# A change to a kernel

A Trainium2 kernel in raw Bass. Each change is traced through the code before it is run; then its result is given, and at the end why.

## The inputs

From the reference program:

~~~python
kernel_name = 'mk_xattn_seq_d2_seqx_r8_7bf2e2'
~~~

The reference program's inputs, by name, type and shape:

~~~text
x: float32 [4, 512, 160]
ctx_768: float32 [4, 77, 96]
L0_xattn_Wq: float32 [160, 160]
L0_xattn_Wk: float32 [96, 160]
L0_xattn_Wv: float32 [96, 160]
L0_xattn_Wq_ca: float32 [4, 160]
L0_xattn_Wk_ca: float32 [96, 160]
L0_xattn_Wv_ca: float32 [96, 160]
L0_xattn_Wout: float32 [160, 160]
L0_xattn_b_out: float32 [160]
L1_xattn_g1: float32 [160]
L1_xattn_be1: float32 [160]
L1_xattn_wq1: float32 [160, 1280]
L1_xattn_wk1: float32 [160, 1280]
L1_xattn_wv1: float32 [160, 1280]
L1_xattn_wo1: float32 [1280, 160]
L1_xattn_bo1: float32 [160]
L1_xattn_g2: float32 [160]
L1_xattn_be2: float32 [160]
L1_xattn_wq2: float32 [160, 1280]
L1_xattn_wk2: float32 [96, 1280]
L1_xattn_wv2: float32 [96, 1280]
L1_xattn_wo2: float32 [1280, 160]
L1_xattn_bo2: float32 [160]
L1_xattn_g3: float32 [160]
L1_xattn_be3: float32 [160]
L1_xattn_w_ff1: float32 [160, 1280]
L1_xattn_b_ff1: float32 [1280]
L1_xattn_w_ff2: float32 [640, 160]
L1_xattn_b_ff2: float32 [160]
~~~

## The kernel

This version passes the check below. Parts that the changes do not touch are left out, as marked.

~~~python
from contextlib import ExitStack
import numpy as np
import concourse.bass as bass
from concourse import mybir
F32 = mybir.dt.float32
F32R = mybir.dt.float32r
ALU = mybir.AluOpType
ACT = mybir.ActivationFunctionType
AX_X = mybir.AxisListType.X
B, S, D = 4, 512, 160
P = 128
QT = S // P
DT = D - P
SK, CTX = 77, 96
NCA = 4
SE = SK - NCA
H0, HD0, HP = 8, 20, 32
G = H0 * HP // P
HG = H0 // G
H1, HD = 20, 64
INNER = H1 * HD
# ... lines 22 to 29 left out
        self.sem = ctx.enter_context(nc.semaphore(name))
        self.per, self.credit, self.step = per, credit, step
    def at(self, b, k):
        return (b * self.per + (k + 1) + self.credit) * self.step
# ... lines 34 to 40 left out
        sb = lambda n, s, d=F32: ctx.enter_context(nc.sbuf_tensor(name + n, s, d))
# ... lines 42 to 44 left out
        self.hi, self.lo, self.tail = sb("y_hi", [P, S], F32R), sb("y_lo", [P, S], F32R), sb("y_tail", [3 * DT, S], F32R)
# ... lines 46 to 63 left out
class Norm:
    def __init__(self, store, i, gain, shift):
        self.before, self.gain, self.shift = i * B, gain, shift
        self.x, self.hat, self.full, self.full_tail = store.x, store.hat, store.full, store.full_tail
        self.hi, self.lo, self.tail, self.stats = store.hi, store.lo, store.tail, store.stats
# ... lines 69 to 93 left out
    def deviations(self, pool, b):
        pool.wait_ge(self.s_moments.sem, self.s_moments.at(self.before + b, QT - 1))
        pool.tensor_tensor(self.veps[:], self.moments[:, :, 1], self.eps[:], ALU.add).then_inc(self.s_veps.sem, 1)
        pool.wait_ge(self.s_veps.sem, self.s_veps.at(self.before + b, 0))
        pool.tensor_tensor(self.rstd[:], self.veps[:], self.half[:], ALU.pow).then_inc(self.s_rstd.sem, 1)
    def standardize(self, dve, b):
        dve.wait_ge(self.s_rstd.sem, self.s_rstd.at(self.before + b, 0))
        dve.wait_ge(self.s_turned.sem, self.s_turned.at(self.before + b, -1))
        for q in range(QT):
            dve.tensor_scalar(self.hat[:, q, :], self.x[:, bass.ds(b * QT + q, 1), :].rearrange("p a d -> p (a d)"),
                              self.moments[:, q, 0:1], self.rstd[:, q:q + 1], ALU.subtract, ALU.mult).then_inc(self.s_hat.sem, 1)
# ... lines 105 to 129 left out
    def round(self, act, b, operands_free):
        operands_free(act)
        hi, _, tail = self.operands(b)
        act.wait_ge(self.s_full.sem, self.s_full.at(self.before + b, 0))
        act.copy(hi[:], self.full[:]).then_inc(self.s_hi.sem, 1)
        act.wait_ge(self.s_full.sem, self.s_full.at(self.before + b, 1))
        act.copy(tail[0:DT, :], self.full_tail[:]).then_inc(self.s_hi.sem, 1)
        act.copy(tail[2 * DT:3 * DT, :], self.full_tail[:]).then_inc(self.s_hi.sem, 1)
# ... lines 138 to 140 left out
    def remainder(self, dve, b, operands_free):
        operands_free(dve)
        hi, lo, tail = self.operands(b)
        dve.wait_ge(self.s_hi.sem, self.s_hi.at(self.before + b, 0))
        dve.tensor_tensor(lo[:], self.full[:], hi[:].bitcast(F32), ALU.subtract).then_inc(self.s_lo.sem, 1)
        dve.wait_ge(self.s_hi.sem, self.s_hi.at(self.before + b, 1))
        dve.tensor_tensor(tail[DT:2 * DT, :], self.full_tail[:], tail[0:DT, :].bitcast(F32), ALU.subtract).then_inc(self.s_lo.sem, 1)
# ... lines 148 to 156 left out
    def project_tokens(self, pe, bank, w, c0, q, n=P):
# ... lines 158 to 161 left out
        return pe.matmul(bank, self.tail[:, t], w.tail[:, c], start=False, stop=True)
class Overlaid:
    def __init__(self, main, tail):
        self.main, self.tail = main, tail
class Split:
    LOADS, ROUNDED, REST = 4, 2, 2
    def __init__(self, ctx, nc, name):
        sb = lambda n, s: ctx.enter_context(nc.sbuf_tensor(name + n, s, F32R))
        self.hi, self.lo, self.tail = sb("hi", [P, INNER]), sb("lo", [P, INNER]), sb("tail", [3 * DT, INNER])
    @staticmethod
    def load(sp, w, raw, loaded):
        sp.dma_start(raw.main[:, :], w[0:P, :]).then_inc(loaded, 16)
        for r in range(3):
            sp.dma_start(raw.tail[r * DT:(r + 1) * DT, :], w[P:D, :]).then_inc(loaded, 16)
# ... lines 176 to 185 stand in the diff
    LEAD = 2
    V_BUF = (0, 1, 2, 0, 1)
# ... lines 188 to 192 left out
    def over(step, b, j, n, more, *rest):
        if j < n:
            step(b, j, *rest)
        elif more:
            step(b + 1, j - n, *rest)
    with ExitStack() as ctx:
        sb = lambda n, s, d=F32: ctx.enter_context(nc.sbuf_tensor("sa_" + n, s, d))
# ... lines 200 to 209 left out
        b_scores, b_turn, b_out, b_proj = [banks.pair(0), banks.pair(2)], banks[4:6], banks[6], banks[7]
# ... lines 211 to 229 left out
        s_o = sig("out_projected", 2, 2)
        s_bias = sig("bias_added", 1)
        s_x = sig("x_updated", 2, 2)
        def following(b, more):
            return (ln, b + 1, b + 1) if more else (next_ln, b + 1, 0)
        def wait_turned_copied(eng, b, u, e):
            s = s_evac_act if e == 1 else s_evac
            eng.wait_ge(s.sem, s.at(b, u))
        @block.tensor
        def _(pe):
# ... lines 240 to 260 left out
            def scores(b, u):
# ... lines 262 to 267 left out
                for i, (a, c) in enumerate(((0, 0), (1, 0), (0, 1))):
                    for e in range(2):
                        rows = slice(e * HD, (e + 1) * HD)
# ... lines 271 to 273 left out
            def turns(b, u):
# ... lines 275 to 277 left out
                for e in range(2):
                    if u == 0:
                        pe.wait_ge(s_x.sem, s_x.at(b, e - 2))
# ... lines 281 to 296 left out
            def project_out(q, first, end):
                for j in range(first, end):
                    last = pe.matmul(b_turn[q // 2][:, q % 2 * D:(q % 2 + 1) * D], att[:, j, q * P:(q + 1) * P],
                                     w_o[:, j, :], start=(j == 0), stop=(j == NPAIR - 1))
                return last
# ... lines 302 to 317 left out
            def batch(b, more):
                for d in range(ND):
# ... lines 320 to 325 left out
                    if d == TURN_MAIN:
                        norm.turn_main(pe, nb, ident, b_proj, lambda: pe.wait_ge(s_klo.sem, s_klo.at(b, d // 2 + 2)))
                    if d == TURN_TAIL:
                        norm.turn_tail(pe, nb, ident, b_proj, lambda: pe.wait_ge(s_klo.sem, s_klo.at(b, d // 2 + 2)))
# ... lines 330 to 346 left out
                for q in range(1, QT):
                    last = project_out(q, 0, NPAIR)
                    if q % 2 == 1:
                        last.then_inc(s_o.sem, 1)
            over_batches(pe, batch)
        @block.scalar
        def _(act):
            for s in (s_exp, s_att, s_evac_act):
                act.sem_inc(s.sem, s.credit)
            def operands_free(b):
                def wait(eng):
                    eng.wait_ge(s_k.sem, s_k.at(b, -1))
# ... lines 359 to 363 left out
            def round_k(b, j, bank=b_proj):
                act.wait_ge(s_k.sem, s_k.at(b, j))
                act.copy(k_parts[:, j % 2, 0, :], bank).then_inc(s_khi.sem, 1)
# ... lines 367 to 374 left out
            def copy_att(b, j):
                act.wait_ge(s_pv.sem, s_pv.at(b, QT * j + QT - 1))
                act.wait_ge(s_o.sem, s_o.at(b, -1))
                act.copy(att[:, j, :], b_out).then_inc(s_att.sem, 1)
            def copy_turned(b, u):
                act.wait_ge(s_turn.sem, s_turn.at(b, 2 * u + 1))
                act.wait_ge(s_pv.sem, s_pv.at(b, u - 2))
                act.copy(turned[:, u % 2, 1, :], b_turn[1]).then_inc(s_evac_act.sem, 1)
# ... lines 383 to 413 left out
        def _(dve):
            for s in (s_qlo, s_klo, s_vsb, s_evac, s_x):
                dve.sem_inc(s.sem, s.credit)
            def operands_free(b):
                def wait(eng):
                    eng.wait_ge(s_k.sem, s_k.at(b, -1))
                return wait
            def rest_q(b, j, bank=b_proj):
                dve.wait_ge(s_qhi.sem, s_qhi.at(b, j))
                dve.scalar_tensor_tensor(out=q_parts[:, j % 2, 1, :], in0=bank, scalar=SCALE1, in1=q_parts[:, j % 2, 0, :].bitcast(F32),
                                         op0=ALU.mult, op1=ALU.subtract).then_inc(s_qlo.sem, 1)
            def rest_k(b, j, bank=b_proj):
                dve.wait_ge(s_khi.sem, s_khi.at(b, j))
                dve.tensor_tensor(k_parts[:, j % 2, 1, :], bank, k_parts[:, j % 2, 0, :].bitcast(F32), ALU.subtract).then_inc(s_klo.sem, 1)
# ... lines 428 to 441 left out
            def update(b):
                for half in range(2):
                    dve.wait_ge(s_o.sem, s_o.at(b, half))
                    if half == 0:
                        dve.wait_ge(s_bias.sem, s_bias.at(b, 0))
                    xt = x[:, bass.ds(b * QT + 2 * half, 2), :].rearrange("p a d -> p (a d)")
                    dve.tensor_tensor(xt, b_turn[half][:, 0:2 * D], xt, ALU.add).then_inc(s_x.sem, 1)
# ... lines 449 to 488 left out
        def _(pool):
# ... lines 490 to 496 left out
            def add_bias(b):
                pool.wait_ge(ln.s_hat.sem, ln.s_hat.at(ln.before + b, QT - 1))
                xt = x[:, bass.ds(b * QT, QT), :]
                pool.tensor_tensor(xt, xt, bias_o[:].unsqueeze(1).broadcast_to([P, QT, D]), ALU.add).then_inc(s_bias.sem, 1)
# ... lines 501 to 503 left out
            def batch(b, more):
                for d in range(ND):
# ... lines 506 to 510 left out
                        norm.deviations(pool, nb)
                    if more and d == LN_AT + 2:
# ... lines 513 to 523 stand in the diff
        self.s_dve = ctx.enter_context(nc.semaphore("ad_turn_bank_copied_dve"))
    @staticmethod
# ... lines 526 to 546 stand in the diff
        return item[0] in ("x", "probs") and item[2] == 1
    def bank(self, banks, item):
# ... lines 549 to 553 left out
    def wait_made(self, eng, item):
        eng.wait_ge(self.s_made, self.items.index(item) + 1)
    def copied(self, item):
        return self.s_dve if Turns.by_vector(item) else self.s_act
    def wait_copied(self, eng, item):
        same = [i for i in self.items if Turns.by_vector(i) == Turns.by_vector(item)]
        eng.wait_ge(self.copied(item), same.index(item) + 1)
def adapter(nc, t, x, ident, ctx_t, banks, splits, raws, later, last, next_ln):
    w = lambda n: t["L0_xattn_" + n]
    with ExitStack() as ctx:
        sb = lambda n, s, d=F32: ctx.enter_context(nc.sbuf_tensor("ad_" + n, s, d))
        sig = lambda n, per=1, credit=0, step=1: Signal(ctx, nc, "ad_" + n, per, credit, step)
# ... lines 566 to 573 stand in the diff
        wk, wv, wk_ca, wv_ca = (sb(n, [CTX, H0, HP]) for n in ("wk", "wv", "wk_ca", "wv_ca"))
        wq_ca = sb("wq_ca", [NCA, H0, HP])
        b_o = sb("b_out", [P, D])
        expand = sb("expand", [CTX, S])
# ... lines 578 to 584 stand in the diff
        k_all = sb("k_all", [P, G, B * SK])
        k_diag = sb("k_diag", [P, 2, G, HG, SE])
        k2_diag = sb("k2_diag", [P, B, G, HG, NCA])
        v_all = sb("v_all", [SE, B, HC])
        v2_t = sb("v2_t", [P, G, B, H0, NCA])
        v2_out = sb("v2_out", [P, D])
        probs = sb("probs", [P, 2, G, HG, SE])
        turned = sb("turned", [SE, 2, G, HG * P])
        probs1 = sb("probs1", [CTX, 4, S])
        turned1 = sb("turned1", [P, HG, QT, CTX])
        hs1 = sb("hs1", [P, G, CTX])
# ... lines 596 to 602 stand in the diff
        columns = lambda c: slice(c * (INNER // B), (c + 1) * (INNER // B))
        chunks = {3 + n: divmod(n, B) for n in range(B * len(splits))}
        flat = lambda tile: tile.rearrange("p a b -> p (a b)")
        ring = Turns(ctx, nc, NU, DELTA)
# ... lines 607 to 612 stand in the diff
        s_zero_pad = ctx.enter_context(nc.semaphore("ad_pad_cleared"))
        s_rounded = sig("weights_rounded", 2)
        s_rest = sig("weights_rest", 2)
# ... lines 616 to 633 left out
        s_pv1 = sig("products1_made", G)
# ... lines 635 to 652 left out
        s_heads = sig("heads_copied")
        s_o = sig("out_projected")
        s_x = sig("x_updated")
# ... lines 656 to 658 left out
        def _(sp):
            rows = t["ctx_768"]
# ... lines 661 to 663 left out
            sp.dma_start(ident[:], t["ident"]).then_inc(s_ident, 16)
            sp.dma_start(context[:], rows.rearrange("b k c -> k b c")).then_inc(s_ctx, 16)
            sp.dma_start(tokens[:], rows[:, SE:SK, :].rearrange("b k c -> k b c")).then_inc(s_ctx, 16)
# ... lines 667 to 669 left out
            for tile, name in ((wq_ca, "Wq_ca"), (wk, "Wk"), (wk_ca, "Wk_ca"), (wv_ca, "Wv_ca"), (wv, "Wv")):
                sp.dma_start(tile[:, :, 0:HD0], by_head(w(name))).then_inc(s_w, 16)
            sp.wait_ge(s_zero, 7)
            for h in range(H0):
                sp.dma_start(wq[to(h), h // HG, :, 0:HD0], by_head(w("Wq")[h * HD0:(h + 1) * HD0, :])).then_inc(s_wq, 16)
            sp.dma_start(x[:, QT:, :], tiles[:, QT:, :]).then_inc(s_xrest, 16)
            for h in range(H0):
                sp.dma_start(wo[to(h), h // HG, :], w("Wout")[h * HD0:(h + 1) * HD0, :]).then_inc(s_wo, 16)
            sp.dma_start(b_o[:], w("b_out").unsqueeze(0).broadcast_to([P, D])).then_inc(s_wo, 16)
# ... lines 679 to 683 left out
            sp.wait_ge(s_rest.sem, s_rest.at(len(chunks) - 1, 1))
# ... lines 685 to 689 left out
        def _(pe):
            next_ln.start_tensor(pe)
            def turn_x(b, g):
                item = ("x", b, g)
                pe.wait_ge(s_pad.sem, s_pad.at(b, 0))
# ... lines 695 to 701 stand in the diff
                pe.wait_ge(s_wq, 16 * H0)
                for k in range(G):
                    ring.wait_copied(pe, ("x", b, k))
                ring.wait_free(pe, item)
                for k in range(G):
                    last = pe.matmul(ring.bank(banks, item), flat(wq[:, k, g * HG:(g + 1) * HG, :]), x_t[:, b % 2, k, :],
                                     start=(k == 0), stop=(k == G - 1))
                last.then_inc(ring.s_made, 1)
            def scores1(s):
                b, p = divmod(s, NP)
                if p == 0:
                    for g in range(G):
                        ring.wait_copied(pe, ("x", b, g))
                if s == 0:
                    pe.wait_ge(s_q1.sem, s_q1.at(0, 0))
                    pe.wait_ge(s_v2t.sem, s_v2t.at(0, G - 1))
                else:
                    pe.wait_ge(s_exp1.sem, s_exp1.at(s - 1, 1))
                for e in range(2):
                    g, j = divmod(2 * p + e, HG)
                    rows = slice(j * HP, (j + 1) * HP)
                    last = pe.matmul(banks[e][0:CTX, :], q1[rows, g, b, :], x_t[rows, b % 2, g, :], start=True, stop=True)
                last.then_inc(s_s1.sem, 1)
            def turn_probs1(s, e):
# ... lines 726 to 728 left out
                for k in range(QT):
                    last = pe.transpose(ring.bank(banks, item)[:, k * CTX:(k + 1) * CTX],
                                        probs1[:, (2 * s + e) % 4, k * P:(k + 1) * P], ident[0:CTX, 0:CTX])
                last.then_inc(ring.s_made, 1)
            def products1(b, g):
                ring.wait_copied(pe, ("probs1", b * NP + 2 * g + 1, 1))
                if b == 0 and g == 0:
                    pe.wait_ge(s_v.sem, s_v.at(0, 1))
                if b > 0 and g == 0:
# ... lines 738 to 744 stand in the diff
                pe.wait_ge(s_hs1.sem, s_hs1.at(b, 0))
                for g in range(G):
                    for k in range(G):
                        last = pe.matmul(b_token[:, g * CTX:(g + 1) * CTX], flat(wq[:, k, g * HG:(g + 1) * HG, :]), hs1[:, k, :],
                                         start=(k == 0), stop=(k == G - 1))
                last.then_inc(s_q2p.sem, 1)
            def scores2(b):
                pe.wait_ge(s_q2.sem, s_q2.at(b, 0))
                pe.wait_ge(s_k2.sem, s_k2.at(0, b))
                for g in range(G):
                    last = pe.matmul(b_token[0:CTX, g * HG * NCA:(g + 1) * HG * NCA], q2[:, g, :],
                                     k2_diag[:, b, g, :, :].rearrange("p h k -> p (h k)"), start=True, stop=True)
                last.then_inc(s_s2.sem, 1)
            def expand_probs2(b):
# ... lines 759 to 762 left out
                pe.matmul(ring.bank(banks, item)[b * HT:(b + 1) * HT, :], flat(probs2[:]), expand[:], start=True, stop=True).then_inc(ring.s_made, 1)
# ... lines 764 to 771 left out
            def scores(u):
                b, q = divmod(u, QT)
                if q == 0:
                    for g in range(G):
                        ring.wait_copied(pe, ("queries", b, g))
# ... lines 777 to 779 left out
                for g in range(G):
                    last = pe.matmul(b_small[:, g, 0:HG * SE], q_t[:, b % 2, g, q * P:(q + 1) * P],
                                     k_diag[:, b % 2, g, :, :].rearrange("p h k -> p (h k)"), start=True, stop=True)
                last.then_inc(s_s.sem, 1)
            def turn_probs(u, g):
# ... lines 785 to 787 left out
                for j in range(HG):
                    last = pe.transpose(ring.bank(banks, item)[0:SE, j * P:(j + 1) * P], probs[:, u % 2, g, j, :], ident[:])
                last.then_inc(ring.s_made, 1)
            def products(u):
# ... lines 792 to 799 stand in the diff
                        last = pe.matmul(b_out[j * HP:(j + 1) * HP, g * P:(g + 1) * P], v_all[:, b, h * HP:(h + 1) * HP],
                                         turned[:, u % 2, g, j * P:(j + 1) * P], start=True, stop=True)
                last.then_inc(s_pv.sem, 1)
# ... lines 803 to 814 stand in the diff
                last = pe.transpose(b_token[0:CTX, b * SK:(b + 1) * SK], context[:, b, :], ident[0:SK, 0:SK])
            last.then_inc(s_cturn.sem, 1)
            for g in range(G):
                turn_x(0, g)
            pe.wait_ge(s_w, 16 * N_W)
            for g in range(G):
                last = pe.matmul(b_small[:, g, 0:B * CTX], flat(wq_ca[:, g * HG:(g + 1) * HG, :]), flat(tokens[:]), start=True, stop=True)
            last.then_inc(s_q1p.sem, 1)
            pe.wait_ge(s_ct.sem, s_ct.at(0, 0))
            for g in range(G):
                cols = slice(g * HG, (g + 1) * HG)
                own_tokens = ctx_t[:, :, SE:SK]
                pe.matmul(b_s1[:, g, 0:NK], flat(wk[:, cols, :]), ctx_t[:, :, 0:SE], start=True, stop=True)
# ... lines 828 to 833 stand in the diff
                if b % 2 == 1:
                    last.then_inc(s_vp.sem, 1)
# ... lines 836 to 850 stand in the diff
                    turn_probs(u - 1, 0)
# ... lines 852 to 878 stand in the diff
            def copy_turned1(s, e):
# ... lines 880 to 882 left out
                if p % 2 == 0 and e == 0 and s > 0:
                    act.wait_ge(s_pv1.sem, s_pv1.at(b, p // 2 - 1))
                act.copy(turned1[:, (2 * p + e) % HG, :, :].rearrange("p k c -> p (k c)"), ring.bank(banks, item)[:, 0:QT * CTX]).then_inc(ring.s_act, 1)
            def exp1(s, e):
                if e == 0:
                    act.wait_ge(s_max1.sem, s_max1.at(s, 0))
                if s >= 2:
                    ring.wait_made(act, ("probs1", s - 2, e))
                i = (2 * s + e) % 4
                act.activation(probs1[:, i, :], banks[e][0:CTX, :], ACT.Exp, bias=negmax1[:, i:i + 1], accum_out=total1[:, i:i + 1]).then_inc(s_exp1.sem, 1)
# ... lines 893 to 896 left out
            def copy_turned(u):
# ... lines 898 to 900 left out
                    act.wait_ge(s_pv.sem, s_pv.at(u - 2, 0))
# ... lines 902 to 910 stand in the diff
                if b >= 2:
                    act.wait_ge(s_s.sem, s_s.at((b - 2) * QT + QT - 1, 0))
                act.activation(q_t[:, b % 2, g, :], ring.bank(banks, item), ACT.Copy, scale=SCALE0).then_inc(ring.s_act, 1)
            def copy_x(b):
                item = ("x", b, 0)
                ring.wait_made(act, item)
                if b >= 2:
                    act.wait_ge(s_s1.sem, s_s1.at((b - 2) * NP + NP - 1, 0))
                    ring.wait_made(act, ("queries", b - 2, 1))
                act.copy(x_t[:, b % 2, 0, :], ring.bank(banks, item)).then_inc(ring.s_act, 1)
            def copy_hs1(b):
                act.wait_ge(s_pv1.sem, s_pv1.at(b, 1))
                if b > 0:
                    act.wait_ge(s_q2p.sem, s_q2p.at(b - 1, 0))
                act.copy(flat(hs1[:]), b_token[:, 0:G * CTX]).then_inc(s_hs1.sem, 1)
            def copy_q2(b):
# ... lines 927 to 929 left out
                act.activation(flat(q2[:]), b_token[:, 0:G * CTX], ACT.Copy, scale=SCALE0).then_inc(s_q2.sem, 1)
            def exp2(b):
                act.wait_ge(s_sub2.sem, s_sub2.at(b, 0))
                act.activation(flat(probs2[:]), flat(probs2[:]), ACT.Exp).then_inc(s_exp2.sem, 1)
            def copy_expanded(b):
                item = ("expanded", b, 0)
                rows = slice(b * HT, (b + 1) * HT)
                ring.wait_made(act, item)
                act.copy(probs2x[rows, :], ring.bank(banks, item)[rows, :]).then_inc(ring.s_act, 1)
            act.wait_ge(s_cturn.sem, s_cturn.at(0, 0))
            act.copy(ctx_t[:].rearrange("p b k -> p (b k)"), b_token[0:CTX, 0:B * SK]).then_inc(s_ct.sem, 1)
# ... lines 941 to 946 stand in the diff
            for s in range(SLOTS):
                b, k = divmod(s, QT)
                u = s - DELTA
# ... lines 950 to 953 left out
                if 1 <= s <= NU:
                    copy_turned1(s - 1, 0)
# ... lines 956 to 962 stand in the diff
                    copy_q2(b - 1)
# ... lines 964 to 967 left out
                if s in chunks:
# ... lines 969 to 986 stand in the diff
        @block.vector
        def _(dve):
            next_ln.start_vector(dve)
            dve.memset(x_pad[:], 0.0).then_inc(s_zero_pad, 1)
# ... lines 991 to 999 stand in the diff
                ring.wait_made(dve, item)
                if b >= 2:
                    dve.wait_ge(s_s1.sem, s_s1.at((b - 2) * NP + NP - 1, 0))
                    ring.wait_made(dve, ("queries", b - 2, 1))
                dve.tensor_copy(x_t[:, b % 2, 1, :], ring.bank(banks, item)).then_inc(ring.s_dve, 1)
            def max1(s):
                i = s % 2 * 2
                dve.wait_ge(s_s1.sem, s_s1.at(s, 0))
                dve.tensor_reduce(negmax1[:, i:i + 2], b_s1[0:CTX, :, :], AX_X, ALU.max, negate=True).then_inc(s_max1.sem, 1)
# ... lines 1009 to 1012 left out
            def shift(u):
# ... lines 1014 to 1020 left out
                dve.tensor_tensor(probs[:, u % 2, :, :, :], s4, m.unsqueeze(3).broadcast_to([P, G, HG, SE]), ALU.subtract).then_inc(s_sub.sem, 1)
            def inverses(u):
                dve.wait_ge(s_exp.sem, s_exp.at(u, 0))
                dve.tensor_reduce(total[:, u % 2, :], probs[:, u % 2, :, :, :].rearrange("p g h k -> p (g h) k"), AX_X, ALU.add).then_inc(s_sum.sem, 1)
# ... lines 1025 to 1031 left out
                dve.tensor_copy(turned[:, u % 2, 1, :], ring.bank(banks, item)[0:SE, :]).then_inc(ring.s_dve, 1)
            def update(u):
# ... lines 1034 to 1040 stand in the diff
                dve.wait_ge(s_s2.sem, s_s2.at(b, 0))
                dve.tensor_reduce(top2[:], s3, AX_X, ALU.max).then_inc(s_top2.sem, 1)
# ... lines 1043 to 1045 left out
                dve.tensor_tensor(probs2[:], s3, spread(top2), ALU.subtract).then_inc(s_sub2.sem, 1)
            def finish2(b):
                dve.wait_ge(s_exp2.sem, s_exp2.at(b, 0))
                dve.tensor_reduce(total2[:], probs2[:], AX_X, ALU.add).then_inc(s_sum2.sem, 1)
# ... lines 1050 to 1053 left out
            pad_x(0)
            copy_x(0)
            dve.wait_ge(s_kp.sem, s_kp.at(0, 0))
            dve.tensor_copy(k_all[:], b_s1[:, :, 0:B * SK]).then_inc(s_ka.sem, 1)
            dve.wait_ge(s_w, 16 * N_W)
            for g in range(G):
# ... lines 1060 to 1080 stand in the diff
                    inverses1(s)
                if 0 <= u - 1 < NU:
# ... lines 1083 to 1094 stand in the diff
                if s == NU - 1:
# ... lines 1096 to 1101 stand in the diff
            for tile in (wq_ca, wk, wk_ca, wv, wv_ca, wq, wo):
                pool.memset(tile[:], 0.0).then_inc(s_zero, 1)
            each = lambda ap: ap.unsqueeze(2)
            mask = own[:, 0, 0:HG]
            def spread_keys(b):
                if b >= 2:
                    pool.wait_ge(s_s.sem, s_s.at((b - 2) * QT + QT - 1, 0))
                pool.tensor_tensor(k_diag[:, b % 2, :, :, :], each(k_all[:, :, b * SE:(b + 1) * SE]).broadcast_to([P, G, HG, SE]),
                                   mask.unsqueeze(1).unsqueeze(3).broadcast_to([P, G, HG, SE]), ALU.mult).then_inc(s_kd.sem, 1)
            def add_bias(b):
                xb = x[:, b * QT:(b + 1) * QT, :]
                pool.wait_ge(s_pad.sem, s_pad.at(b, 0))
                pool.tensor_tensor(xb, xb, b_o[:].unsqueeze(1).broadcast_to([P, QT, D]), ALU.add).then_inc(s_bias.sem, 1)
# ... lines 1115 to 1117 left out
            for b in range(B):
                c = B * SE + b * NCA
                pool.tensor_tensor(k2_diag[:, b, :, :, :], each(k_all[:, :, c:c + NCA]).broadcast_to([P, G, HG, NCA]),
                                   mask.unsqueeze(1).unsqueeze(3).broadcast_to([P, G, HG, NCA]), ALU.mult).then_inc(s_k2.sem, 1)
            for s in range(SLOTS):
                b, k = divmod(s, QT)
                u = s - DELTA
# ... lines 1125 to 1128 left out
                        pool.tensor_scalar(probs1[:, i, :], probs1[:, i, :], inverse1[:, i:i + 1], 1.0, ALU.mult, ALU.mult).then_inc(s_norm1.sem, 1)
                if 0 <= u < NU:
# ... lines 1131 to 1138 stand in the diff
                    add_bias(b)
                if s == NU - 2:
                    next_ln.deviations(pool, 0)
class Folded:
# ... lines 1143 to 1148 left out
    def __init__(self, ctx, nc):
        sb = lambda n, s, d: ctx.enter_context(nc.sbuf_tensor("fold_" + n, s, d))
        self.hi, self.lo = (sb(n, [P, B, self.CHUNKS, self.EVEN], F32R) for n in ("hi", "lo"))
        self.tail = sb("tail", [3 * DT, B, self.CHUNKS, self.EVEN], F32R)
        self.values = sb("values", [self.WIDTH, B, self.TILES, D], F32)
    def rows(self, i):
        return min(self.WIDTH, H1 * SK - self.STARTS[i])
    def pair(self, tile, j):
        at = lambda h: h // self.CH * self.EVEN + h % self.CH * SK
        first, step = at(2 * j), at(2 * j + 1) - at(2 * j)
        both = tile.rearrange("p b c k -> p b (c k)")[:, :, first:first + 2 * step]
# ... lines 1160 to 1167 left out
def crossattn(nc, block, x, x_ready, ident, ctx_t, ln, next_ln, wq_t, w_k, w_v, w_o, folded, bias_o, banks, next_w, next_parts, later):
# ... lines 1169 to 1180 left out
    with ExitStack() as ctx:
        sb = lambda n, s, d=F32: ctx.enter_context(nc.sbuf_tensor("ca_" + n, s, d))
# ... lines 1183 to 1192 left out
        raw = Overlaid(wq_t[:].rearrange("p j d -> p (j d)")[:, 0:INNER], w_k[:])
        b_main, b_tail, b_u, b_k, b_v = banks.pair(0), banks.pair(2), banks.pair(4), banks[6], banks[7]
        b_scores, b_turn, b_out = [banks.pair(0), banks.pair(2)], banks[4:6], banks[6:8]
# ... lines 1196 to 1222 left out
        s_x = sig("x_updated", 1, 2)
        s_raw, s_later = (ctx.enter_context(nc.semaphore(f"ca_{n}_loaded")) for n in ("raw", "later"))
        s_rounded = sig("next_rounded", Split.ROUNDED)
        s_rest = sig("next_rest", Split.REST)
        columns = lambda b: slice(b * (INNER // B), (b + 1) * (INNER // B))
# ... lines 1228 to 1238 left out
        def wait_turn_bank(pe, t, what):
# ... lines 1240 to 1243 left out
            else:
                t0, before = turns_of[n]
                if before in ("main", "tail"):
                    norm, nb = following(t0 // QT)
                    pe.wait_ge(norm.s_full.sem, norm.s_full.at(norm.before + nb, 0 if before == "main" else 1))
                else:
                    pe.wait_ge(s_evac.sem, s_evac.at(t0, before))
        def operands_free(b):
            def wait(eng):
                if b >= 2:
                    eng.wait_ge(s_scores.sem, s_scores.at(QT * (b - 2) + QT - 1, 1))
# ... lines 1255 to 1269 left out
        def _(pe):
# ... lines 1271 to 1278 left out
            def main(j):
# ... lines 1280 to 1284 left out
            def tail(j):
# ... lines 1286 to 1328 left out
            def products(t, g):
# ... lines 1330 to 1332 left out
                if g == 0:
                    pe.wait_ge(s_x.sem, s_x.at(t - 2, 0))
# ... lines 1335 to 1381 left out
        two = B // 2
# ... lines 1383 to 1446 left out
        def _(dve):
# ... lines 1448 to 1450 left out
            low = slice(2 * DT, 3 * DT)
# ... lines 1452 to 1471 left out
            def update(t):
                dve.wait_ge(s_pv.sem, s_pv.at(t, NG - 1))
                if t % QT == 0:
                    dve.wait_ge(s_bias.sem, s_bias.at(t // QT, 0))
                dve.tensor_tensor(x[:, t, :], b_out[t % 2][:, 0:D], x[:, t, :], ALU.add).then_inc(s_x.sem, 1)
# ... lines 1477 to 1556 left out
def feedfwd(nc, block, cross, x, ident, ln, w_1, b_1, w_2, bias_o, banks, out):
    with ExitStack() as ctx:
        sb = lambda n, s, d=F32: ctx.enter_context(nc.sbuf_tensor("ff_" + n, s, d))
# ... lines 1560 to 1562 left out
        b_gate, b_a, b_out, b_ln = banks[0:2], banks[2:4], banks[4:6], banks[6:8]
# ... lines 1564 to 1567 left out
        s_o = sig("out_projected", 2, 1)
        s_bias = sig("bias_added", 1)
        s_x = sig("x_updated", QT, QT)
# ... lines 1571 to 1675 left out
def build(nc, t, out):
    w = lambda n: t["L1_xattn_" + n]
    with ExitStack() as ctx:
        psum = ctx.enter_context(nc.psum_tensor("banks", [P, 8, 512], F32))
        banks = Banks(psum)
        keep = lambda n, s, d=F32: ctx.enter_context(nc.sbuf_tensor(n, s, d))
        x = keep("x", [P, B * QT, D])
        ident = keep("ident", [P, P])
# ... lines 1684 to 1695 left out
        with ExitStack() as early:
            wa, wc = (Split(early, nc, f"w{c}_") for c in "ac")
            w_o1 = early.enter_context(nc.sbuf_tensor("w_o1", [P, NPAIR, D], F32))
# ... lines 1699 to 1703 left out
            tail = early.enter_context(nc.sbuf_tensor("raw_tail", [3 * DT, INNER], F32))
            raws = [Overlaid(main[:].rearrange("p j d -> p (j d)")[:, 0:INNER], rest[:]) for main, rest in ((wq_t, w_k2), (w_o2, w_v2), (w_o1, tail))]
# ... lines 1706 to 1729 left out
~~~

## The check

Each version is built for the chip and then run in the instruction-level simulator with its race detector on. The run must end, and the outputs must be finite and agree with the reference within bounds. A version can fail by a data race, a semaphore race, a deadlock, NaN or inf, wrong values, a read of memory that it has not written, or a refusal by the build. The simulator fills memory that was never written with NaN and refuses most reads of bytes that still belong to an earlier tile. The race detector takes semaphore waits and drains, with what follows from them, as order. Queue order serves between TensorE's matmuls and transposes, except in the row-tile case below; on another engine it does not order a compute instruction's write after an earlier compute instruction's read, whatever the distance. It also counts as data races, when nothing orders them, two engines on one PSUM bank and 32-partition quadrant, reads included; two matmuls from different row tiles of one tiling mode into one bank and quadrant; and two Pool instructions in which different Q7 cores both read or both write the same 16 partitions, the cores being counted from each operand's start partition. A wait on an engine's compute instruction covers its earlier compute instructions. Most reads of SBUF or PSUM bytes last written under another tensor's name are refused, padding included.

## Change 1, to the kernel above

~~~diff
--- before.py
+++ after.py
@@ -176,10 +176,12 @@
     def round(self, act, raw, c, rounded):
         act.copy(self.hi[:, c], raw.main[:, c]).then_inc(rounded, 1)
         act.copy(self.tail[:, c], raw.tail[:, c]).then_inc(rounded, 1)
-    def rest(self, dve, raw, c, made):
+    def rest(self, eng, raw, c, made, first=0):
         low = slice(2 * DT, 3 * DT)
-        dve.tensor_tensor(self.lo[:, c], raw.main[:, c], self.hi[:, c].bitcast(F32), ALU.subtract).then_inc(made, 1)
-        dve.tensor_tensor(self.tail[low, c], raw.tail[low, c], self.tail[low, c].bitcast(F32), ALU.subtract).then_inc(made, 1)
+        eng.tensor_tensor(self.lo[:, c], raw.main[:, c], self.hi[:, c].bitcast(F32), ALU.subtract).then_inc(made, 1)
+        if first:
+            eng.wait_ge(made, first)
+        eng.tensor_tensor(self.tail[low, c], raw.tail[low, c], self.tail[low, c].bitcast(F32), ALU.subtract).then_inc(made, 1)
 def selfattn(nc, block, x, ident, ln, next_ln, w_q, w_k, w_v, w_o, bias_o, banks):
     NU = NPAIR * QT
     ND = NU // 2
@@ -513,11 +515,12 @@
                         add_bias(b + 1)
             over_batches(pool, batch)
         return lambda eng: eng.wait_ge(s_x.sem, s_x.at(B - 1, 1))
+OUT_LAG = 7
 class Turns:
     BANKS = (2, 3)
     def __init__(self, ctx, nc, units, delta):
         self.items = []
-        for s in range(units + delta + 3):
+        for s in range(units + OUT_LAG):
             self.items += Turns.of_slot(s, units, delta)
         self.s_made = ctx.enter_context(nc.semaphore("ad_turn_bank_filled"))
         self.s_act = ctx.enter_context(nc.semaphore("ad_turn_bank_copied_act"))
@@ -526,21 +529,19 @@
     def of_slot(s, units, delta):
         b, k = divmod(s, QT)
         u = s - delta
-        out = [("x", 0, g) for g in range(G)] if s == 0 else []
+        out = [("x", 0, g) for g in range(G)] + [("queries", 0, g) for g in range(G)] if s == 0 else []
         out += [("probs1", s - 1, e) for e in range(2)] if 1 <= s <= units else []
         out += [("probs", u - 1, g) for g in range(G)] if 1 <= u <= units else []
-        if k == 0 and b < B:
-            out += [("queries", b, 0)]
+        if k == 0 and b + 1 < B:
+            out += [("x", b + 1, g) for g in range(G)]
         if k == 1 and b + 1 < B:
-            out += [("x", b + 1, 0)]
+            out += [("queries", b + 1, 0)]
         if k == 2 and 1 <= b <= B:
             out += [("expanded", b - 1, 0)]
         if k == 2 and b == 0:
             out += [("token_outputs", 0, 0)]
-        if k == 2 and b + 1 < B:
-            out += [("x", b + 1, 1)]
-        if k == 3 and b < B:
-            out += [("queries", b, 1)]
+        if k == 3 and b + 1 < B:
+            out += [("queries", b + 1, 1)]
         return out
     @staticmethod
     def by_vector(item):
@@ -566,8 +567,9 @@
         HC = H0 * HP
         NP = H0 // 2
         NU = B * QT
-        DELTA = 4
+        DELTA = 1
         SLOTS = NU + DELTA + 3
+        HR = 5
         HT = H0 * NCA
         wq = sb("wq", [P, G, H0, HP])
         wo = sb("wo", [P, G, D])
@@ -578,7 +580,7 @@
         own = sb("own", [P, G, H0])
         context = sb("context", [SK, B, CTX])
         tokens = sb("tokens", [NCA, B, CTX])
-        x_pad = sb("x_pad", [P, 2, QT, H0, HP])
+        x_pad = sb("x_pad", [P, 3, QT, H0, HP])
         x_t = sb("x_t", [P, 2, G, S])
         q_t = sb("q_t", [P, 2, G, S])
         q1 = sb("q1", [P, G, B, CTX])
@@ -596,7 +598,7 @@
         q2 = sb("q2", [P, G, CTX])
         probs2 = sb("probs2", [CTX, H0, NCA])
         probs2x = sb("probs2x", [P, S])
-        heads = sb("heads", [P, 2, G, P])
+        heads = sb("heads", [P, HR, G, P])
         negmax1, total1, inverse1 = (sb(n, [CTX, 4]) for n in ("negmax1", "total1", "inverse1"))
         top, total, inverse = (sb(n, [P, 2, H0]) for n in ("top", "total", "inverse"))
         top2, total2, inverse2 = (sb(n, [CTX, H0]) for n in ("top2", "total2", "inverse2"))
@@ -607,6 +609,8 @@
         NK = B * SE
         b_s1, b_small, b_token, b_out = banks.pair(0), banks.pair(5), banks[7], banks[4]
         OUT = G * P
+        out_banks = {NU - 3: banks[5], NU - 2: banks[6]}
+        out_of = lambda u: out_banks.get(u, b_out)[:, OUT:OUT + D]
         s_ident, s_in, s_xrest, s_w, s_wq, s_wo, s_raw, s_later, s_last, s_ctx = (ctx.enter_context(nc.semaphore(f"ad_{n}_loaded")) for n in
             ("ident", "first_x", "other_x", "weights", "wq", "out_weights", "raw", "later", "last", "context"))
         s_zero = ctx.enter_context(nc.semaphore("ad_cleared"))
@@ -695,7 +699,7 @@
                 ring.wait_free(pe, item)
                 for q in range(QT):
                     last = pe.transpose(ring.bank(banks, item)[:, q * P:(q + 1) * P],
-                                        x_pad[:, b % 2, q, g * HG:(g + 1) * HG, :].rearrange("p h c -> p (h c)"), ident[:])
+                                        x_pad[:, b % 3, q, g * HG:(g + 1) * HG, :].rearrange("p h c -> p (h c)"), ident[:])
                 last.then_inc(ring.s_made, 1)
             def project_queries(b, g):
                 item = ("queries", b, g)
@@ -738,7 +742,7 @@
                     pe.wait_ge(s_sub2.sem, s_sub2.at(b - 1, 0))
                 for k in range(QT):
                     for j in range(HG):
-                        last = pe.matmul(b_token[j * HP:(j + 1) * HP, g * CTX:(g + 1) * CTX], x_pad[:, b % 2, k, HG * g + j, :],
+                        last = pe.matmul(b_token[j * HP:(j + 1) * HP, g * CTX:(g + 1) * CTX], x_pad[:, b % 3, k, HG * g + j, :],
                                          turned1[:, j, k, :], start=(k == 0), stop=(k == QT - 1))
                 last.then_inc(s_pv1.sem, 1)
             def project_hs1(b):
@@ -792,8 +796,8 @@
                 b = u // QT
                 for g in range(G):
                     ring.wait_copied(pe, ("probs", u, g))
-                if u > 0:
-                    pe.wait_ge(s_x.sem, s_x.at(u - 1, 0))
+                if u >= OUT_LAG - DELTA - 2:
+                    pe.wait_ge(s_x.sem, s_x.at(u - (OUT_LAG - DELTA - 2), 0))
                 for g in range(G):
                     for j in range(HG):
                         h = g * HG + j
@@ -803,12 +807,14 @@
             def project_out(u):
                 b, q = divmod(u, QT)
                 rows = slice(b * HT, (b + 1) * HT)
-                pe.wait_ge(s_heads.sem, s_heads.at(u, 0))
+                pe.wait_ge(s_heads.sem, s_heads.at(min(u + 3, NU - 1), 0))
+                if u == NU - 1:
+                    pe.wait_ge(s_x.sem, s_x.at(NU - QT, 0))
                 if q == 0:
                     ring.wait_copied(pe, ("expanded", b, 0))
                 for g in range(G):
-                    pe.matmul(b_out[:, OUT:OUT + D], heads[:, u % 2, g, :], wo[:, g, :], start=(g == 0), stop=False)
-                pe.matmul(b_out[:, OUT:OUT + D], probs2x[rows, q * P:(q + 1) * P], v2_out[rows, :], start=False, stop=True).then_inc(s_o.sem, 1)
+                    pe.matmul(out_of(u), heads[:, u % HR, g, :], wo[:, g, :], start=(g == 0), stop=False)
+                pe.matmul(out_of(u), probs2x[rows, q * P:(q + 1) * P], v2_out[rows, :], start=False, stop=True).then_inc(s_o.sem, 1)
             pe.wait_ge(s_ident, 16)
             pe.wait_ge(s_ctx, 32)
             for b in range(B):
@@ -828,6 +834,9 @@
                 pe.matmul(b_s1[:, g, NK:NK + B * NCA], flat(wk_ca[:, cols, :]), own_tokens, start=True, stop=True)
                 last = pe.matmul(b_s1[:, g, NK + B * NCA:NK + 2 * B * NCA], flat(wv_ca[:, cols, :]), own_tokens, start=True, stop=True)
             last.then_inc(s_kp.sem, 1)
+            scores1(0)
+            for g in range(G):
+                project_queries(0, g)
             for b in range(B):
                 bank = (b_out, b_token)[b // 2]
                 last = pe.matmul(bank[0:SE, b % 2 * HC:(b % 2 + 1) * HC], ctx_t[:, b, 0:SE], flat(wv[:]), start=True, stop=True)
@@ -836,15 +845,17 @@
             for s in range(SLOTS):
                 b, k = divmod(s, QT)
                 u = s - DELTA
-                if s < NU:
+                if 1 <= s < NU:
                     scores1(s)
+                if k == 3 and b < B:
+                    products1(b, 0)
                 if 1 <= s <= NU:
                     turn_probs1(s - 1, 0)
                     turn_probs1(s - 1, 1)
                 if k == 1 and 1 <= b <= B:
                     project_hs1(b - 1)
-                if 0 <= u - 3 < NU:
-                    project_out(u - 3)
+                if 0 <= s - OUT_LAG < NU - 3:
+                    project_out(s - OUT_LAG)
                 if 0 <= u < NU:
                     scores(u)
                 if 0 <= u - 1 < NU:
@@ -852,27 +863,26 @@
                     turn_probs(u - 1, 1)
                 if 0 <= u - 2 < NU:
                     products(u - 2)
-                if k == 0 and b < B:
-                    project_queries(b, 0)
+                if k == 0 and b + 1 < B:
+                    turn_x(b + 1, 0)
+                    turn_x(b + 1, 1)
                 if k == 0 and 1 <= b <= B:
                     products1(b - 1, 1)
-                if k == 1 and b + 1 < B:
-                    turn_x(b + 1, 0)
                 if k == 1 and 1 <= b <= B:
                     scores2(b - 1)
+                if k == 1 and b + 1 < B:
+                    project_queries(b + 1, 0)
                 if k == 2 and 1 <= b <= B:
                     expand_probs2(b - 1)
                 if s == 2:
                     token_outputs()
-                if k == 2 and b + 1 < B:
-                    turn_x(b + 1, 1)
-                if k == 2 and b < B:
-                    products1(b, 0)
-                if k == 3 and b < B:
-                    project_queries(b, 1)
+                if k == 3 and b + 1 < B:
+                    project_queries(b + 1, 1)
                 if s == NU + 1:
                     pe.wait_ge(s_exp1.sem, s_exp1.at(NU - 1, 1))
                     next_ln.turn(pe, 0, ident, banks[0:2], lambda i: None)
+            for u in range(NU - 3, NU):
+                project_out(u)
         @block.scalar
         def _(act):
             next_ln.start_scalar(act)
@@ -902,9 +912,9 @@
                 act.copy(turned[:, u % 2, 0, :], ring.bank(banks, item)[0:SE, :]).then_inc(ring.s_act, 1)
             def copy_heads(u):
                 act.wait_ge(s_pv.sem, s_pv.at(u, 0))
-                if u >= 2:
-                    act.wait_ge(s_o.sem, s_o.at(u - 2, 0))
-                act.copy(flat(heads[:, u % 2, :, :]), b_out[:, 0:G * P]).then_inc(s_heads.sem, 1)
+                if u >= HR:
+                    act.wait_ge(s_o.sem, s_o.at(u - HR, 0))
+                act.copy(flat(heads[:, u % HR, :, :]), b_out[:, 0:G * P]).then_inc(s_heads.sem, 1)
             def copy_queries(b, g):
                 item = ("queries", b, g)
                 ring.wait_made(act, item)
@@ -941,6 +951,10 @@
             copy_x(0)
             act.wait_ge(s_q1p.sem, s_q1p.at(0, 0))
             act.activation(q1[:].rearrange("p g b c -> p g (b c)"), b_small[:, :, 0:B * CTX], ACT.Copy, scale=SCALE0).then_inc(s_q1.sem, 1)
+            exp1(0, 0)
+            exp1(0, 1)
+            for g in range(G):
+                copy_queries(0, g)
             for i, bank in enumerate((b_out, b_token)):
                 act.wait_ge(s_vp.sem, s_vp.at(0, i))
                 act.copy(flat(v_all[:, 2 * i:2 * i + 2, :]), bank[0:SE, 0:2 * HC]).then_inc(s_v.sem, 1)
@@ -956,7 +970,7 @@
                     copy_turned1(s - 1, 1)
                 if k == 2 and 1 <= b <= B:
                     exp2(b - 1)
-                if s < NU:
+                if 1 <= s < NU:
                     exp1(s, 0)
                     exp1(s, 1)
                 if k == 1 and 1 <= b <= B:
@@ -969,18 +983,18 @@
                     i, c = chunks[s]
                     act.wait_ge(s_raw, 16 * Split.LOADS * len(splits))
                     splits[i][1].round(act, raws[i], columns(c), s_rounded.sem)
-                if k == 0 and b < B:
-                    copy_queries(b, 0)
+                if k == 0 and b + 1 < B:
+                    copy_x(b + 1)
                 if k == 1 and b + 1 < B:
-                    copy_x(b + 1)
+                    copy_queries(b + 1, 0)
                 if k == 2 and 1 <= b <= B:
                     copy_expanded(b - 1)
                 if s == 2:
                     item = ("token_outputs", 0, 0)
                     ring.wait_made(act, item)
                     act.copy(v2_out[:], ring.bank(banks, item)[:, 0:D]).then_inc(ring.s_act, 1)
-                if k == 3 and b < B:
-                    copy_queries(b, 1)
+                if k == 3 and b + 1 < B:
+                    copy_queries(b + 1, 1)
                 if s == NU + 1:
                     act.wait_ge(s_later, 16 * len(later))
                     next_ln.scale_and_round(act, 0, banks[0:2], lambda eng: None)
@@ -991,9 +1005,9 @@
             dve.wait_ge(s_zero_pad, 1)
             dve.wait_ge(s_in, 16)
             def pad_x(b):
-                if b >= 2:
-                    dve.wait_ge(s_pv1.sem, s_pv1.at(b - 2, 1))
-                dve.tensor_copy(x_pad[:, b % 2, :, :, 0:HD0].rearrange("p q h c -> p (q h) c"),
+                if b >= 3:
+                    dve.wait_ge(s_pv1.sem, s_pv1.at(b - 3, 1))
+                dve.tensor_copy(x_pad[:, b % 3, :, :, 0:HD0].rearrange("p q h c -> p (q h) c"),
                                 x[:, b * QT:(b + 1) * QT, :].rearrange("p q (h c) -> p (q h) c", h=H0)).then_inc(s_pad.sem, 1)
             def copy_x(b):
                 item = ("x", b, 1)
@@ -1034,7 +1048,7 @@
                 dve.wait_ge(s_o.sem, s_o.at(u, 0))
                 if u % QT == 0:
                     dve.wait_ge(s_bias.sem, s_bias.at(u // QT, 0))
-                dve.tensor_tensor(x[:, u, :], b_out[:, OUT:OUT + D], x[:, u, :], ALU.add).then_inc(s_x.sem, 1)
+                dve.tensor_tensor(x[:, u, :], out_of(u), x[:, u, :], ALU.add).then_inc(s_x.sem, 1)
             s3 = b_token[0:CTX, 0:HT].rearrange("p (h k) -> p h k", h=H0)
             spread = lambda tile: tile[:].unsqueeze(2).broadcast_to([CTX, H0, NCA])
             def shift2(b):
@@ -1060,21 +1074,20 @@
                 each = b_s1[:, g, B * SK:B * SK + B * NCA].rearrange("p (b t) -> p b t", b=B)
                 dve.tensor_tensor(v2_t[:, g, :, :, :], each.unsqueeze(2).broadcast_to([P, B, H0, NCA]),
                                   own[:, g, :].unsqueeze(1).unsqueeze(3).broadcast_to([P, B, H0, NCA]), ALU.mult).then_inc(s_v2t.sem, 1)
+            max1(0)
+            dve.wait_ge(s_xrest, 16)
+            pad_x(1)
             for s in range(SLOTS):
                 b, k = divmod(s, QT)
                 u = s - DELTA
                 if k == 2 and 1 <= b <= B:
                     shift2(b - 1)
-                if s == 1:
-                    dve.wait_ge(s_xrest, 16)
-                if k == 1 and b + 1 < B:
-                    pad_x(b + 1)
-                if s < NU:
+                if 1 <= s < NU:
                     max1(s)
                 if k == 2 and 1 <= b <= B:
                     finish2(b - 1)
-                if 0 <= u - 3 < NU:
-                    update(u - 3)
+                if 0 <= s - OUT_LAG < NU - 3:
+                    update(s - OUT_LAG)
                 if 0 <= u < NU:
                     shift(u)
                 if s < NU:
@@ -1083,12 +1096,10 @@
                     copy_turned(u - 1)
                 if 0 <= u < NU:
                     inverses(u)
-                if k == 2 and b + 1 < B:
+                if k == 0 and b + 1 < B:
                     copy_x(b + 1)
-                if s in chunks:
-                    i, c = chunks[s]
-                    dve.wait_ge(s_rounded.sem, s_rounded.at(s - 3, 1))
-                    splits[i][1].rest(dve, raws[i], columns(c), s_rest.sem)
+                if k == 3 and b + 2 < B:
+                    pad_x(b + 2)
                 if s == NU - 2:
                     dve.wait_ge(s_x.sem, s_x.at(QT - 1, 0))
                     next_ln.statistics(dve, 0)
@@ -1096,6 +1107,8 @@
                     next_ln.standardize(dve, 0)
                 if s == NU + 1:
                     next_ln.remainder(dve, 0, lambda eng: None)
+            for u in range(NU - 3, NU):
+                update(u)
         @block.gpsimd
         def _(pool):
             next_ln.start_gpsimd(pool)
@@ -1131,8 +1144,13 @@
                     pr = probs[:, u % 2, :, :, :].rearrange("p g h k -> p (g h) k")
                     pool.wait_ge(s_inv.sem, s_inv.at(u, 0))
                     pool.tensor_tensor(pr, pr, inverse[:, u % 2, :].unsqueeze(2).broadcast_to([P, H0, SE]), ALU.mult).then_inc(s_norm.sem, 1)
-                if k == 2 and 1 <= b < B:
-                    spread_keys(b)
+                if s in chunks:
+                    i, c = chunks[s]
+                    pool.wait_ge(s_rounded.sem, s_rounded.at(s - 3, 1))
+                    splits[i][1].rest(pool, raws[i], columns(c), s_rest.sem, s_rest.at(s - 3, 0))
+                    pool.wait_ge(s_rest.sem, s_rest.at(s - 3, 1))
+                if k == 2 and b + 1 < B:
+                    spread_keys(b + 1)
                 if s == 3:
                     pool.wait_ge(s_wo, 16 * N_WO)
                 if k == 3 and b < B:
~~~

### Trace

1. Hunks in order.
- `Split.rest`: takes any engine and an optional wait on `made` between its two subtractions.
- `OUT_LAG = 7`; the `Turns` item list runs over 23 slots instead of 16+4+3 = 23, so the length is unchanged.
- `of_slot`: queries of batch 0 join slot 0; x of b+1 at k=0, queries of b+1 at k=1 and k=3.
- `DELTA` 4→1, so `SLOTS` = 20; `HR = 5`.
- `x_pad` gets 3 slots, `heads` 5.
- `out_banks`: u=13 to bank 5, u=14 to bank 6, the rest to bank 4.
- `turn_x`, `products1` index `b % 3`.
- `products` waits `s_x.at(u-4)`; `project_out` waits `s_heads.at(min(u+3,15))`.
- PE prologue gains `scores1(0)` and `project_queries(0,g)`; the loop is reordered; three trailing `project_out`.
- ACT: `copy_heads` uses `HR`; prologue gains `exp1(0,e)`, `copy_queries(0,g)`.
- DVE: prologue gains `max1(0)`, `pad_x(1)`; `rest` leaves; three trailing `update`.
- Pool: receives `rest`; `spread_keys(b+1)` at k=2.

2. Constants: QT=4, G=2, HG=4, HP=32, NP=4, NU=16, DT=32, NK=292. `b_s1` is banks 0 and 1, the ring is banks 2 and 3, `b_out` is bank 4, `b_small` banks 5 and 6, `b_token` bank 7.

3. Banks 0 and 1 in the prologue. Does `scores1(0)` overwrite the key projections before they are copied? DVE reads `b_s1` for `k_all`, then for `v2_t`. `scores1(0)` has `pe.wait_ge(s_v2t.sem, s_v2t.at(0, G - 1))`, and a wait on DVE's last `v2_t` product covers the earlier `k_all` copy. It also waits `s_q1`, which ACT raises after `copy_x(0)` and `s_q1p`, both fed by earlier PE work. `max1(0)` waits `s_s1.at(0,0)`, `exp1(0,0)` waits `s_max1`; DVE and ACT therefore take the banks in turn. `scores1(1)` waits `s_exp1.at(0,1)`.

4. Prologue cycle? PE: scores1(0), queries(0,0), queries(0,1), value matmuls. ACT: exp1(0,0..1), copy_queries, value copies. The ring order is x00, x01, q00, q01, probs1..., as PE issues them. Each query needs the x copies, which precede `exp1` on ACT and `max1` on DVE. `project_queries` waits `s_wq` = 128, issued by SP after `s_zero` 7 from Pool's first memsets. No cycle. The value matmul into `b_token` follows `s_ct`, waited earlier on PE.

5. Ring order within a slot. PE issues probs1, probs, x (k=0), queries 0 (k=1), expanded, token_outputs, queries 1 (k=3), matching `of_slot`. At slot 0: x(1,0), x(1,1); `turn_x(1,g)` waits `s_pad.at(1,0)`, now raised in DVE's prologue after `max1(0)`, needing nothing later on PE. ACT order: copy_turned1, copy_turned (position in hidden lines), copy_x, queries, expanded. `wait_free` itself is not printed.

6. `turned1` has four slots, index `(2p+e) % 4`. `products1(b,0)` now stands at k=3 ahead of `turn_probs1`; it waits the copy of ("probs1", 4b+1, 1), made at slot 4b+2. ACT's `copy_turned1(4b+2,0)` at slot 4b+3 waits `s_pv1.at(b,0)`, which PE raises at the head of that slot. `copy_turned1(4b+4,0)` at slot 4b+5 waits `s_pv1.at(b,-1)`, i.e. for s'=4b+4 the product (b,1) issued at slot 4b+4. Both directions are ordered and acyclic.

7. Bank 7. `products1(b,0)` waits `s_sub2.at(b-1)`, raised by `shift2` at DVE slot 4b+2, one slot earlier. `copy_hs1(b)` reads after `s_pv1.at(b,1)`; `project_hs1` waits `s_hs1`. The chain is intact.

8. `x_pad`, `x_t`, `q_t`. `pad_x(2)` runs at slot 3 into slot index 2, which the whole-tile memset covers. `pad_x(3)` at DVE slot 7 overwrites index 0 after `s_pv1.at(0,1)` (PE slot 4, later than `turn_x(0)`). `copy_x(2)` at slot 4 waits `s_s1.at(3)` (PE slot 3) and queries(0,1). `copy_queries(2,0)` at slot 5 waits `s_s.at(3)`; `scores(3)` is at slot 4. `scores(4)` at slot 5 needs queries(1,1), copied at slot 3. `add_bias(b)` waits `s_pad.at(b)`, so the read of x comes first.

9. `k_diag`. `spread_keys(1)` at slot 2, `scores(4)` at slot 5. `spread_keys(2)` at slot 6 waits `s_s.at(3)`. `spread_keys(0)` and the `s_kd` wait sit in omitted lines.

10. Bank 4. In PE slot s: `project_out(s-7)`, then `products(s-3)`. With u = s-3, `products(u)` waits `s_x.at(u-4)`, the update of s-7, which frees DVE's read. `project_out(v)` waits `s_heads.at(v+3)`: the copy after `products(v+3)` of slot s-1, the last ACT read of the bank. DVE's earlier `update(v-1)` is covered by the wait in `products(v+3)`. ACT `copy_heads(u)` follows `products(u)`, so follows `update(u-4)`; `update(u-3)` follows `project_out(u-3)`, so follows `copy_heads(u)`. For u=0..3 no update precedes; the value copy from `b_out` is covered by `s_v.at(0,1)` in `products1(0,0)` at the head of slot 3, before `products(0)`. The row-tile matmul on `probs2x[rows]` (32 rows) differs in tiling mode from its 128-row neighbours, so the row-tile rule does not pair it with them.

11. Tail. `products(15)` is at slot 18 and waits update(11). `project_out(12)` at slot 19 waits heads 15. `project_out(13)` and `(14)` write banks 5 and 6, columns 256..415. Last reader there is DVE `shift(15)` at slot 16; `turn_probs(15)` consumes normalised probs derived from it, and `products(15)` follows, so the read is done. `project_out(15)` waits `s_x.at(12)` before rewriting bank 4. `copy_heads(u)` waits `s_o.at(u-5)`, issued at slot u+2, before `products(u)` at u+3. `expanded(b)` is made at slot 4b+6, needed at 4b+7. `statistics` at slot 14 needs update(3), slot 10.

12. Pool legality. All operands of `rest` are SBUF. The output is float32r written by GpSimd; the Trainium skill does not say whether that is accepted. The second subtraction starts all three operands at partition 64 with 32 partitions.

13. Pool neighbours. Cores count from each operand's start partition. The first subtraction covers 0..127: cores 4 and 5 serve 64..95. The second starts at 64: cores 0 and 1 serve 64..95. Chunk n has `s_rest.at(n,0)` = 2n+1, which is 1 at n=0, so `if first` holds; `eng.wait_ge(made, first)` finishes the first subtraction and all earlier Pool work. `pool.wait_ge(s_rest.sem, s_rest.at(s - 3, 1))` = 2n+2 then fences the next Pool instruction. Both sides are closed.

14. Removed DVE block: it carried `s_rounded.at(s-3,1)`, now on Pool. That wait stalls Pool until ACT rounds in slot s, ahead of ACT's copy_x and queries; Pool's normalisation of slot s precedes it, and `spread_keys`, `add_bias` are needed only slots later. DVE loses its own wait on rounding, but SP still waits the final `s_rest`. How later readers of `lo` are ordered is in omitted lines.

15. Space grows by 4096 B (`x_pad`) plus 3072 B (`heads`) per partition; the total cannot be formed.

16. No printed line leads to a fault. Open risks are a build refusal of the float32r Pool output or of space, and hidden ring waits. The riskiest new access is `project_out(15)` and its neighbours on bank 4, closed by `pe.wait_ge(s_x.sem, s_x.at(NU - QT, 0))` with the `s_heads` wait. The forecast is a pass.

Verdict before the run: it passes the check (chance of passing: 62 in 100).

### Result

The version passed the check. It also gave the right result on a Trainium2 chip.

## Why change 1 passed

A near version failed with a data race:

~~~text
RaceCondition: Serialization hazard (Pool instruction with Q7 core 0 reading SBUF partitions 64-79 then Pool instruction with Q7 core 4 reading SBUF partitions 64-79): the earlier instruction is Pool instruction #33 and engine Pool is only synchronized with Pool instructions through #32 when the current instruction issues; two Q7 cores both reading, or both writing, the same 16 SBUF partitions at the same time can corrupt data and hang the Pool engine (seen on trn2 hardware). Make the Pool engine wait for the earlier instruction's completion before it issues the current one.
Earlier instruction:
[cut]
~~~

From that version to this one:

~~~diff
--- before.py
+++ after.py
@@ -1149,4 +1149,5 @@
                     pool.wait_ge(s_rounded.sem, s_rounded.at(s - 3, 1))
                     splits[i][1].rest(pool, raws[i], columns(c), s_rest.sem, s_rest.at(s - 3, 0))
+                    pool.wait_ge(s_rest.sem, s_rest.at(s - 3, 1))
                 if k == 2 and b + 1 < B:
                     spread_keys(b + 1)
~~~

The change moves `Split.rest` from VectorE to Pool. The checker counts Q7 cores from each operand's start partition and reports two unordered Pool instructions in which different cores both read, or both write, the same 16 partitions. That rule comes from the check's description and the message. The Trainium skill's GPSIMD page says that consecutive Pool instructions are no barrier between cores.

The tail subtraction works on `low = slice(2 * DT, 3 * DT)`, partitions 64 to 95, so core 0 reads 64-79. A 128-partition instruction reads 64-79 on core 4. That is the order in the message: core 0 first, core 4 next. The earlier instruction (#33) is likely the tail subtraction, and the later one likely the next full-height Pool instruction; the names are cut.

The near version lacks `pool.wait_ge(s_rest.sem, s_rest.at(s - 3, 1))`. For chunk n it waits for 2n+2, the tail subtraction's own increment, before Pool goes on. The other side is closed by `eng.wait_ge(made, first)` at 2n+1. In the earlier kernel `rest` ran on VectorE, where the rule does not apply. Whether the near version misbehaves on a chip: not run.

The trace in hindsight. Step 13 decided it: both fences, 2n+1 and 2n+2, recount correctly, and the near version fails without the second.

Step 9 holds: `spread_keys(0)` and the `s_kd` wait are in left-out lines, and its slots recount correctly. Step 4 slips in its ring order: `of_slot` puts x(1,0) and x(1,1) of slot 0 between q01 and the first probs1, as step 5 has it. Step 6 slips in a label: with its b, `copy_turned1(4b+4,0)` waits `s_pv1.at(b + 1, -1)`; the product (b,1) it names is right. Neither slip touches the verdict.

The result settles steps 12 and 15: the build accepts the float32r output on Pool and the extra 7168 B per partition. Steps 5, 9 and 14 rested on left-out lines (`wait_free`, `spread_keys(0)`, readers of `lo`), as did the chain from `shift(15)` in step 11. The `s_rest` signature behind step 13's values is printed. Step 16 named bank 4 as the riskiest place; the near run points to the Pool fence.

To carry over. When work moves onto Pool and an operand starts at a partition other than 0, count the Q7 cores from that start and check that a completion wait or an explicit drain stands both before and after the instruction, against Pool neighbours with which different cores would both read, or both write, the same 16 partitions.
